# A change to a kernel

A Trainium2 kernel in raw Bass. Each change is traced through the code before it is run; then its result is given, and at the end why.

## The inputs

From the reference program:

~~~python
kernel_name = 'mk_conv_seq_d2_conv_nchw192_914bc8'
~~~

The reference program's inputs, by name, type and shape:

~~~text
x: float32 [8, 192, 64, 64]
L0_conv_ln_w: float32 [192]
L0_conv_ln_b: float32 [192]
L0_conv_in_proj_w: float32 [384, 192]
L0_conv_conv_w: float32 [192, 1, 3, 3]
L0_conv_conv_b: float32 [192]
L0_conv_x_proj_w: float32 [4, 20, 192]
L0_conv_dt_proj_w: float32 [4, 192, 12]
L0_conv_dt_proj_b: float32 [4, 192]
L0_conv_A_log: float32 [4, 192, 4]
L0_conv_Ds: float32 [4, 192]
L0_conv_out_norm_w: float32 [192]
L0_conv_out_norm_b: float32 [192]
L0_conv_out_proj_w: float32 [192, 192]
L1_conv_g_w: float32 [96, 192]
L1_conv_g_b: float32 [96]
L1_conv_theta_w: float32 [96, 192]
L1_conv_theta_b: float32 [96]
L1_conv_phi_w: float32 [96, 192]
L1_conv_phi_b: float32 [96]
L1_conv_W_w: float32 [192, 96]
L1_conv_W_b: float32 [192]
~~~

## The kernel

This version passes the check below. Parts that the changes do not touch are left out, as marked.

~~~python
from contextlib import ExitStack
import numpy as np
import concourse.bass as bass
from concourse import mybir
F32 = mybir.dt.float32
F32R = mybir.dt.float32r
ALU = mybir.AluOpType
ACT = mybir.ActivationFunctionType
AX = mybir.AxisListType
B, C, HH, WW = 8, 192, 64, 64
L = HH * WW
P = 128
R = C - P
NS, RANK, K = 4, 12, 4
O = 96
T = 512
NCH = L // T
RPC = T // WW
NX = RANK + 2 * NS
NT = NS + NS // 2
NP = NT // 2
LO = 32
PW = WW + 2
G = K * NCH
MT = L // P
MP = MT // 2
NU = 4 * NCH
ALOG_MAX = 85.0
V_LNW, V_LNB, V_CB, V_DS, V_ONW, V_ONB, V_WB = 0, 2, 4, 6, 14, 16, 18
V_A, V_TAP, V_TB, V_PB, NV = 20, 44, 62, 63, 64
def build(nc, nb, x, vec, w_in, w_x, w_dt, sel, fold, ident, w_out, w_att, gb, w_w, out):
    xr = x.rearrange("b c h w -> b c (h w)")
    outr = out.rearrange("b c h w -> b c (h w)")
    ctx = ExitStack()
    with ctx:
        def sb(name, shape, dt=F32, where=ctx):
            return where.enter_context(nc.sbuf_tensor(name, shape, dt))
        def sem(name):
            return ctx.enter_context(nc.semaphore(name))
        pad0 = sb("pad0", [P, PW * PW])
        pad1 = sb("pad1", [P, PW * PW])
        gate = sb("gate", [P, 2, L])
# ... lines 43 to 48 left out
        ctx.push(kx)
        vecs = sb("vecs", [P, NV])
        negA = sb("negA", [P, K * NT])
        dsum = sb("dsum", [P, 2])
        eps = sb("eps", [P, 1])
        win0 = sb("win0", [P, 4 * P])
        win1 = sb("win1", [R, 4 * P])
        wx0 = sb("wx0", [P, K * 64])
        wx1 = sb("wx1", [P, K * 64])
        wdt = sb("wdt", [NX + 1, K * 2 * P])
        selr = sb("selr", [64, NT * P], F32R)
        foldw = sb("foldw", [P, R])
        eye = sb("eye", [P, P])
        skip0 = sb("skip0", [P, P])
        skip1 = sb("skip1", [P, R])
        avg = sb("avg", [P, P])
        wo0 = sb("wo0", [P, C])
        wo1 = sb("wo1", [R, C])
        wa0 = sb("wa0", [P, 3 * O])
        wa1 = sb("wa1", [R, 3 * O])
        gbr = sb("gbr", [1, O])
        ww = sb("ww", [O, C])
        ones = sb("ones", [P, P])
        padi = [pad0[:, :].rearrange("p (h w) -> p h w", w=PW), pad1[:, :].rearrange("p (h w) -> p h w", w=PW)]
        Y = [pad0, pad1]
        def chunk(t, c, order, lo=0, hi=P):
            if order == 0:
                return t[lo:hi, bass.ds(c * T, T)].rearrange("p (a b) -> p a b", b=WW)
            return t[lo:hi, 0:L].rearrange("p (h w) -> p w h", w=WW)[:, bass.ds(c * RPC, RPC), :]
        def flat(ap):
            return ap.rearrange("p (a b) -> p a b", b=WW)
        vx = ExitStack()
        gth = sb("gth", [P, MT, O + 1], F32R, where=vx)
        gtl = sb("gtl", [P, MT, O + 1], F32R, where=vx)
        thf = sb("thf", [O, T], where=vx)
        thc = [[sb(f"thc{q}{i}", [O + 1, T], F32R, where=vx) for i in range(2)] for q in range(2)]
        mx = sb("mx", [P, 4, NU // 4], where=vx)
        lnx = ExitStack()
        xa = sb("xa", [P, 2, T], where=lnx)
        xb = sb("xb", [R, 2, T], where=lnx)
        da = sb("da", [P, T], where=lnx)
        db = sb("db", [R, T], where=lnx)
        sqa = sb("sqa", [P, T], where=lnx)
        sqb = sb("sqb", [R, T], where=lnx)
        lnv = sb("lnv", [P, T], where=lnx)
        rstd = sb("rstd", [P, T], where=lnx)
        na = sb("na", [P, T], where=lnx)
        nb_ = sb("nb", [R, T], where=lnx)
        oa = sb("oa", [P, T], where=lnx)
        ob = sb("ob", [R, T], where=lnx)
        yt = sb("yt", [R, 2, T], where=lnx)
        phf = sb("phf", [O, T], where=lnx)
        zs = sb("zs", [P, 2, T], where=lnx)
        cs = sb("cs", [P, 2, T], where=lnx)
        lnx.close()
        aty = ExitStack()
        pf = sb("pf", [P, 2, 2, T], where=aty)
# ... lines 106 to 127 left out
        ps = ctx.enter_context(nc.psum_tensor("ps", [P, 8, T], F32))
        rows = [nc.dram_tensor(f"rows{i}", [NS, T], F32, kind="Internal").ap() for i in range(2)]
        s_load = sem("s_load")
        stage_done = sem("stage_done")
        mark = sem("mark")
        stages = 4
        def barrier(eng, b, n):
            eng.sem_inc(mark, 1)
            eng.drain().then_inc(stage_done, 1)
            eng.wait_ge(stage_done, b * (5 * stages) + (5 * (n + 1) + 5))
            eng.sem_inc(mark, 1)
        S = {n: sem(n) for n in (
            "consts_set", "dsum_set", "borders_set", "scan_set", "att_set", "thc_set", "mx_link",
            "x_loaded0", "x_loaded1", "x_free", "mean_ready", "dev_ready", "sq_ready", "var_ready", "rstd_ready",
            "scaled", "norm_ready", "z_ready", "xc_ready", "zs_ready", "gate_ready", "tap_ready",
            "conv_link", "conv_ready", "cs_ready", "u_ready",
            "xdbl_ready", "xd_ready", "xhi_ready", "xlo_ready", "dtpre_ready", "soft_ready", "res_ready", "sp_ready",
            "dt_ready", "du_ready", "dA_ready", "rows_saved", "b_loaded0", "b_loaded1", "cbc_ready", "dbu_ready", "scan_link",
            "hc_ready", "summed", "y0_added", "y1_added", "zero_h",
            "yt_ready", "mix_link", "gated_ready", "mixed", "x1_ready", "phi_ready", "phf_ready", "phh_ready", "phl_ready",
            "gt_ready", "gth_ready", "gtl_ready",
            "theta_ready", "thf_ready", "thh_ready", "thl_ready", "top_ready", "top_read", "nmx_ready", "shift_ready",
            "thc_ready", "st_ready", "pf_ready", "ph_ready", "pl_ready", "pv_ready", "yraw_ready", "den_ready", "inv_link", "rden_ready",
            "rb_ready", "yn_ready", "wy_ready", "fin_ready", "out_stored")}
        block = ctx.enter_context(nc.Block())
        LOADS = [(vecs[:, :], vec), (win0[:, :], w_in[0:P]), (win1[:, :], w_in[P:C]), (wx0[:, :], w_x[0:P]), (wx1[:, :], w_x[P:2 * P]),
                 (wdt[:, :], w_dt), (foldw[:, :], fold), (eye[:, :], ident), (wo0[:, :], w_out[0:P]), (wo1[:, :], w_out[P:C]),
                 (wa0[:, :], w_att[0:P]), (wa1[:, :], w_att[P:C]), (gbr[:, :], gb), (ww[:, :], w_w), (gate[0:64, 0, 0:12 * P], sel)]
        NL = 16 * len(LOADS)
        def run_chunks(eng, b, body):
            def place(k, n):
                k, n = k + n // NCH, n % NCH
                return (k, n if k < 2 else NCH - 1 - n) if 0 <= k < K else None
            for k in range(K):
                for n in range(NCH):
                    body(k, n % 2, b * G + (k * NCH + n), place(k, n - 1), place(k, n), place(k, n + 1), place(k, n + 2))
        def run_project(eng, step):
            step(-1, 1, "n")
            step(0, 0, "np")
            step(1, 1, "np")
            step(2, 0, "npc")
            with eng.Fori(0, (NCH - 4) // 2) as cc:
                for e in range(2):
                    step(cc * 2 + (3 + e), (3 + e) % 2, "npcu")
            step(NCH - 1, 1, "pcu")
            step(NCH, 0, "cu")
            step(NCH + 1, 1, "cu")
            step(NCH + 2, 0, "u")
        def run_mix(eng, step):
            step(-1, 1, "n")
            step(0, 0, "np")
            with eng.Fori(0, (NCH - 4) // 2) as cc:
                for e in range(2):
                    step(cc * 2 + (1 + e), (1 + e) % 2, "np")
            step(NCH - 3, 1, "np")
            step(NCH - 2, 0, "np")
            step(NCH - 1, 1, "p")
# ... lines 185 to 190 left out
        TOPS = [0] + [2] * 7 + [3] * 6 + [0] * 2
        FIRST_TOP = [sum(TOPS[:m]) for m in range(MP)]
        assert sum(TOPS) == NU
        LAG = 2
        DEN_AT, RB_AT, WY_AT, WR_AT = 3, 4, 7, 9
        @block.sync
        def _(sp):
            for dst, src in LOADS:
                sp.dma_start(dst, src).then_inc(s_load, 16)
            sp.wait_ge(s_load, NL)
            barrier(sp, 0, -1)
            with sp.Fori(0, nb) as b:
                def loads(n):
                    with sp.Fori(0, NCH // 2) as cc:
                        for q in range(2):
                            i = (b * 2 + n) * NCH + cc * 2 + q
                            sp.wait_ge(S["x_free"], i + 1)
                            sl = bass.ds((cc * 2 + q) * T, T)
                            sp.dma_start(xa[:, q, :], xr[b, 0:P, sl]).then_inc(S[f"x_loaded{q}"], 16)
                            sp.dma_start(xb[:, q, :], xr[b, P:C, sl]).then_inc(S[f"x_loaded{q}"], 16)
                loads(0)
                barrier(sp, b, 0)
                def body(k, par, g, before, now, nxt, after):
                    sp.wait_ge(S["xd_ready"], g + 1)
                    sp.wait_ge(S["dbu_ready"], g * NP + 1)
                    sp.dma_start(rows[par], xd[RANK:RANK + NS, :]).then_inc(S["rows_saved"], 16)
                    sp.wait_ge(S["rows_saved"], g * 16 + 32)
                    whole = rows[par].rearrange("n t -> (n t)").unsqueeze(0).to_broadcast([P, NS * T])
                    sp.dma_start(bs[par][:, 0:2, :, :].rearrange("p q e t -> p (q e t)"), whole).then_inc(S[f"b_loaded{par}"], 16)
                    for half in range(2):
                        part = rows[par].rearrange("(e w) t -> w e t", w=2)[half:half + 1].to_broadcast([R, 2, T])
                        sp.dma_start(bs[par][half * R:half * R + R, 2, :, :], part).then_inc(S[f"b_loaded{par}"], 16)
                run_chunks(sp, b, body)
                barrier(sp, b, 1)
                loads(1)
                barrier(sp, b, 2)
                with sp.Fori(0, NCH) as c:
                    sp.wait_ge(S["fin_ready"], (b * NCH + c) * 2 + 4)
                    sl = bass.ds(c * T, T)
                    sp.dma_start(outr[b, 0:P, sl], fa[:, 0, :]).then_inc(S["out_stored"], 16)
                    sp.dma_start(outr[b, P:C, sl], fa[0:R, 1, :]).then_inc(S["out_stored"], 16)
                sp.wait_ge(S["out_stored"], b * (32 * NCH) + (32 * NCH + 32))
                barrier(sp, b, 3)
        @block.tensor
        def _(pe):
            mm = pe.matmul
            barrier(pe, 0, -1)
            def mean_of(bank, a, r, s):
                mm(ps[:, bank, :], avg[:, :], a, start=True, stop=False)
                mm(ps[:, bank, :], avg[0:R, :], r, start=False, stop=True).then_inc(S[s], 1)
            with pe.Fori(0, nb) as b:
                def two(bank, part):
                    w0 = slice(part * P, part * P + P)
                    mm(ps[:, bank, :], win0[:, w0], na[:, :], start=True, stop=False)
                    return mm(ps[:, bank, :], win1[:, w0], nb_[:, :], start=False, stop=True)
                def step(c, par, which):
                    i, j = b * NCH + c, b * NCH + (c + 1)
                    n = (b * 2) * NCH + (c + 1)
                    q = 1 - par
                    if "n" in which:
                        pe.wait_ge(S[f"x_loaded{q}"], (b * 2) * (16 * NCH) + (c + 1 - q) * 16 + 32)
                        mean_of(0, xa[:, q, :], xb[:, q, :], "mean_ready")
                    if "p" in which:
                        pe.wait_ge(S["norm_ready"], i * 2 + 4)
                        pe.wait_ge(S["gate_ready"], i + 1)
                        two(4, 2)
                        two(5, 3).then_inc(S["z_ready"], 1)
                    if "n" in which:
                        pe.wait_ge(S["sq_ready"], n * 2 + 2)
                        mean_of(1, sqa[:, :], sqb[:, :], "var_ready")
                    if "p" in which:
                        pe.wait_ge(S["tap_ready"], i * 2 + 2)
                        two(2, 0)
                        two(3, 1).then_inc(S["xc_ready"], 1)
                run_project(pe, step)
                barrier(pe, b, 0)
                def xdbl(k, c, g):
                    pe.wait_ge(S["xlo_ready"], g + 1)
                    order = k % 2
                    mm(flat(ps[0:64, 0, :]), wx0[:, k * 64:k * 64 + 64], chunk(u[:, 0], c, order), start=True, stop=False,
                       skip_group_check=True)
                    mm(flat(ps[0:64, 0, :]), wx1[:, k * 64:k * 64 + 64], chunk(u[:, 1], c, order), start=False,
                       stop=True, skip_group_check=True).then_inc(S["xdbl_ready"], 1)
# ... lines 274 to 312 left out
                def body(k, par, g, before, now, nxt, after):
                    if after:
                        xdbl(*after, g + 2)
                    if before:
                        sum_rest(*before, g - 1)
                    spread(1, par, g)
                    if after:
                        dtproj(after[0], g + 2)
                    sum_first(*now, g)
                    spread(2, par, g)
                    sum_second(g)
                    if nxt:
                        spread(0, 1 - par, g + 1)
# ... lines 326 to 331 left out
                run_chunks(pe, b, body)
                sum_rest(K - 1, 0, g_0 + G - 1)
                barrier(pe, b, 1)
                i_0 = b * NCH
                def theta_of(xa_, xb_):
                    mm(ps[0:O, 7, :], wa0[:, 0:O], xa_, start=True, stop=False)
                    mm(ps[0:O, 7, :], wa1[:, 0:O], xb_, start=False, stop=True).then_inc(S["theta_ready"], 1)
                def top(j, i, par, t, m, bank):
                    if j == 0:
                        pe.wait_ge(S["thh_ready"], i + 1)
                    pe.wait_ge(S["top_read"], i * NU + (j + 1))
                    mm(ps[:, bank, :], thc[par][0][0:O, t * P:(t + 1) * P], phh[0:O, bass.ds(m * T, T)],
                       start=True, stop=True).then_inc(S["top_ready"], 1)
                def early_top(c, t):
                    m = c - 1
                    if t == 0:
                        pe.wait_ge(S["phh_ready"], i_0 + c)
                        pe.wait_ge(S["thh_ready"], i_0 + 1)
                    pe.wait_ge(S["top_read"], i_0 * NU + m * 4 + (t + 1))
                    mm(ps[:, 6 + t % 2, :], thc[0][0][0:O, t * P:(t + 1) * P], phh[0:O, bass.ds(m * T, T)],
                       start=True, stop=True).then_inc(S["top_ready"], 1)
                def step(c, par, which):
                    i, j = b * NCH + c, b * NCH + (c + 1)
                    n = (b * 2 + 1) * NCH + (c + 1)
                    q = 1 - par
                    if "n" in which:
                        pe.wait_ge(S["yt_ready"], j + 1)
                        mean_of(0, pad0[:, bass.ds((c + 1) * T, T)], yt[:, q, :], "mean_ready")
                    if "p" in which:
                        pe.wait_ge(S["gated_ready"], i * 2 + 4)
                        for bank, lo, hi in ((2, 0, P), (3, P, C)):
                            mm(ps[0:hi - lo, bank, :], wo0[:, lo:hi], oa[:, :], start=True, stop=False)
                            m = mm(ps[0:hi - lo, bank, :], wo1[:, lo:hi], ob[:, :], start=False, stop=True)
                        m.then_inc(S["mixed"], 1)
                    if "n" in which:
                        pe.wait_ge(S["sq_ready"], n * 2 + 2)
                        mean_of(1, sqa[:, :], sqb[:, :], "var_ready")
                    early = "p" in which and not (isinstance(c, int) and c == 0)
                    if early:
                        early_top(c, 0)
                        early_top(c, 1)
                    if "p" in which:
                        pe.wait_ge(S["x1_ready"], i * 2 + 2)
                        pe.wait_ge(S["phl_ready"], i + 1)
                        mm(ps[0:O, 4, :], wa0[:, O:2 * O], na[:, :], start=True, stop=False)
                        mm(ps[0:O, 4, :], wa1[:, O:2 * O], nb_[:, :], start=False, stop=True)\
                            .then_inc(S["phi_ready"], 1)
                        if not early:
                            theta_of(na[:, :], nb_[:, :])
                        pe.wait_ge(S["gtl_ready"], i + 1)
                        for t in range(T // P):
                            dst = ps[:, 5, t * P:t * P + O]
                            mm(dst, na[:, t * P:(t + 1) * P], wa0[:, 2 * O:3 * O], start=True, stop=False)
                            mm(dst, nb_[:, t * P:(t + 1) * P], wa1[:, 2 * O:3 * O], start=False, stop=False)
                            m = mm(dst, ones[0:1, :], gbr[:, :], start=False, stop=True)
                        m.then_inc(S["gt_ready"], 1)
                    if early:
                        early_top(c, 2)
                        early_top(c, 3)
                run_mix(pe, step)
                barrier(pe, b, 2)
                def theta(c, i, before):
                    if before:
                        pe.wait_ge(S["fin_ready"], i * 2 - 2)
                    theta_of(pad0[:, bass.ds(c * T, T)], pad1[0:R, bass.ds(c * T, T)])
                def shift(i):
# ... lines 398 to 488 left out
        def _(act):
            A = act.activation
            act.preload_act_table_set("natural_log_exp_and_others")
            act.wait_ge(s_load, NL)
            A(selr[:, :], gate[0:64, 0, NT * P:2 * NT * P], ACT.Copy)
            act.wait_ge(S["consts_set"], 1)
            A(negA[:, :], negA[:, :], ACT.Exp).then_inc(S["consts_set"], 1)
            barrier(act, 0, -1)
            with act.Fori(0, nb) as b:
                def squares(n):
                    act.wait_ge(S["dev_ready"], n * 2 + 2)
                    A(sqa[:, :], da[:, :], ACT.Square).then_inc(S["sq_ready"], 1)
                    A(sqb[:, :], db[:, :], ACT.Square).then_inc(S["sq_ready"], 1)
                def deviation(n):
                    act.wait_ge(S["var_ready"], n + 1)
                    A(lnv[:, :], ps[:, 1, :], ACT.Ln, bias=eps[:, :]).then_inc(S["rstd_ready"], 1)
                    act.wait_ge(S["rstd_ready"], n * 2 + 1)
                    A(rstd[:, :], lnv[:, :], ACT.Exp, scale=-0.5).then_inc(S["rstd_ready"], 1)
                def sigmoid(dst, src, name, at):
                    A(dst, src, ACT.Exp, scale=-1.0).then_inc(S[name], 1)
                    act.wait_ge(S[name], at + 1)
                    A(dst, dst, ACT.Ln, bias=1.0).then_inc(S[name], 1)
                    act.wait_ge(S[name], at + 2)
                    A(dst, dst, ACT.Exp, scale=-1.0).then_inc(S[name], 1)
                def step(c, par, which):
                    i, j = b * NCH + c, b * NCH + (c + 1)
                    n = (b * 2) * NCH + (c + 1)
                    if "n" in which:
                        squares(n)
                    if "u" in which:
                        w = b * NCH + (c - 3)
                        act.wait_ge(S["conv_ready"], w * 2 + 2)
                        act.wait_ge(S["u_ready"], w + 1)
                        sigmoid(cs[:, :, :], u[:, :, bass.ds((c - 3) * T, T)], "cs_ready", w * 3)
                    if "p" in which:
                        act.wait_ge(S["z_ready"], i + 1)
                        act.wait_ge(S["gate_ready"], i + 1)
                        sigmoid(zs[:, :, :], ps[:, 4:6, :], "zs_ready", i * 3)
                    if "n" in which:
                        deviation(n)
                    if "p" in which:
                        act.wait_ge(S["xc_ready"], i + 1)
                        for r in range(2):
                            A(padi[r][:, bass.ds(c * RPC + 1, RPC), 1:1 + WW], flat(ps[:, 2 + r, :]), ACT.Copy)
                        for r in range(2):
                            A(u[:, r, bass.ds(c * T, T)], ps[:, 2 + r, :], ACT.Identity,
                              bias=vecs[:, V_CB + r:V_CB + r + 1],
                              scale=vecs[:, V_TAP + 9 * r + 4:V_TAP + 9 * r + 5]).then_inc(S["tap_ready"], 1)
                run_project(act, step)
                barrier(act, b, 0)
# ... lines 539 to 571 left out
                def body(k, par, g, before, now, nxt, after):
                    s = g * NP
                    decay(k, 1, 0, s + 1, par, g)
                    if after:
                        copy_xd(g + 2)
                    decay(k, 1, 1, s + 1, par, g)
                    if before:
                        add_y1(*before, g - 1)
                    decay(k, 2, 0, s + 2, par, g)
                    if after:
                        soft_abs(g + 2)
                    decay(k, 2, 1, s + 2, par, g)
                    if after:
                        soft_exp(g + 2)
                    if nxt:
                        decay(nxt[0], 0, 0, s + 3, 1 - par, g + 1)
                        decay(nxt[0], 0, 1, s + 3, 1 - par, g + 1)
                    if after:
                        copy_high(par, g + 2)
                        soft_log(par, g + 2)
                    add_y0(*now, g)
# ... lines 593 to 608 left out
                def split_theta(i, par):
                    act.wait_ge(S["theta_ready"], i + 1)
                    A(thf[:, :], ps[0:O, 7, :], ACT.Identity, bias=vecs[0:O, V_TB:V_TB + 1])\
                        .then_inc(S["thf_ready"], 1)
                    act.wait_ge(S["thf_ready"], i + 1)
                    A(thc[par][0][0:O, :], thf[:, :], ACT.Copy).then_inc(S["thh_ready"], 1)
                def copy_rem(c, q):
                    A(yt[:, q, :], pad1[R:P, bass.ds(c * T, T)], ACT.Copy).then_inc(S["yt_ready"], 1)
                def step(c, par, which):
                    i, j = b * NCH + c, b * NCH + (c + 1)
                    n = (b * 2 + 1) * NCH + (c + 1)
                    if "n" in which:
                        squares(n)
                        deviation(n)
                    if "p" in which:
                        act.wait_ge(S["x1_ready"], i * 2 + 2)
                        A(pad0[:, bass.ds(c * T, T)], na[:, :], ACT.Copy)
                        A(pad1[0:R, bass.ds(c * T, T)], nb_[:, :], ACT.Copy)
                        act.wait_ge(S["phi_ready"], i + 1)
                        A(phf[:, :], ps[0:O, 4, :], ACT.Identity, bias=vecs[0:O, V_PB:V_PB + 1])\
                            .then_inc(S["phf_ready"], 1)
                        act.wait_ge(S["phf_ready"], i + 1)
                        A(phh[0:O, bass.ds(c * T, T)], phf[:, :], ACT.Copy).then_inc(S["phh_ready"], 1)
                        if not isinstance(c, int) or c + 2 < NCH:
                            copy_rem(c + 2, par)
                        act.wait_ge(S["gt_ready"], i + 1)
                        A(gth[:, bass.ds(c * 4, 4), 0:O], ps[:, 5, :].rearrange("p (t n) -> p t n", n=P)[:, :, 0:O],
                          ACT.Copy).then_inc(S["gth_ready"], 1)
                        act.wait_ge(S["phl_ready"], i + 2)
                        if isinstance(c, int) and c == 0:
                            split_theta(i, 0)
# ... lines 640 to 643 left out
                def take_shift(i, par):
                    act.wait_ge(S["thl_ready"], i + 1)
                    act.wait_ge(S["shift_ready"], i + 1)
                    A(thc[par][0][O:O + 1, :], ps[O:O + 1, 7, :], ACT.Copy).then_inc(S["thc_ready"], 1)
                def read_sum(i):
                    act.wait_ge(S["pv_ready"], i * MP + (MP + 2))
                    act.wait_ge(S["yn_ready"], i + 1)
                    A(yraw[:, :], ps[0:O + 1, 4, :], ACT.Copy).then_inc(S["yraw_ready"], 1)
                i_0 = b * NCH
                def attend(c, par, before, nxt):
                    i = i_0 + c
                    for mp in range(MP):
# ... lines 656 to 667 left out
                        act.wait_ge(S["pv_ready"], s + 1)
                        A(ph[:, mp % 2, :, :], pf[:, mp % 2, :, :], ACT.Copy).then_inc(S["ph_ready"], 1)
                act.wait_ge(S["thc_set"], b * 2 + 2)
                take_shift(i_0, 0)
                run_attend(act, attend)
                read_sum(i_0 + (NCH - 1))
                barrier(act, b, 3)
        @block.gpsimd
        def _(pool):
            pool.wait_ge(s_load, NL)
            pool.memset(avg[:, :], 1.0 / C)
            pool.memset(ones[:, :], 1.0)
            pool.memset(eps[:, :], 1e-5)
            barrier(pool, 0, -1)
            with pool.Fori(0, nb) as b:
                for t in padi:
                    for edge in (t[:, 0:1, :], t[:, PW - 1:PW, :], t[:, 1:PW - 1, 0:1], t[:, 1:PW - 1, PW - 1:PW]):
                        m = pool.memset(edge, 0.0)
                        m.then_inc(S["borders_set"], 1)
                def step(c, par, which):
                    j = b * NCH + (c + 1)
                    if "u" in which:
                        w = b * NCH + (c - 3)
                        pool.wait_ge(S["cs_ready"], w * 3 + 3)
                        sl = bass.ds((c - 3) * T, T)
                        pool.tensor_tensor(u[:, :, sl], u[:, :, sl], cs[:, :, :], ALU.mult).then_inc(S["u_ready"], 1)
                    if "n" in which:
                        pool.wait_ge(S["scaled"], j * 2 + 2)
                        if "p" in which:
                            pool.wait_ge(S["xc_ready"], j)
                        pool.sem_inc(mark, 1)
                        pool.tensor_scalar(na[:, :], da[:, :], vecs[:, V_LNW:V_LNW + 1], vecs[:, V_LNB:V_LNB + 1],
                                           ALU.mult, ALU.add).then_inc(S["norm_ready"], 1)
                        pool.tensor_scalar(nb_[:, :], db[:, :], vecs[0:R, V_LNW + 1:V_LNW + 2],
                                           vecs[0:R, V_LNB + 1:V_LNB + 2], ALU.mult, ALU.add)\
                            .then_inc(S["norm_ready"], 1)
                run_project(pool, step)
                barrier(pool, b, 0)
                def residue(par, g):
                    pool.wait_ge(S["res_ready"], g + 1)
# ... lines 708 to 716 left out
                def drive(q, s, par, g):
                    if q == 0:
                        pool.wait_ge(S[f"b_loaded{par}"], (g - par) * 24 + 48)
                    pool.wait_ge(S["scan_link"], s * 2 + 2)
                    r = 0 if 2 * q < NS else 1
                    pool.tensor_tensor(dbu[:, q, :, :], bs[par][:, q, :, :],
                                       du[:, r:r + 1, :].to_broadcast([P, 2, T]), ALU.mult).then_inc(S["dbu_ready"], 1)
                def body(k, par, g, before, now, nxt, after):
                    if nxt:
                        residue(1 - par, g + 1)
                        times_u(*nxt, 1 - par, g + 1)
                        for q in range(NP):
                            drive(q, (g + 1) * NP + q, 1 - par, g + 1)
                g_0 = b * G
                residue(0, g_0)
                times_u(0, 0, 0, g_0)
                for q in range(NP):
                    drive(q, g_0 * NP + q, 0, g_0)
                run_chunks(pool, b, body)
                barrier(pool, b, 1)
                for n, (t, v) in enumerate(((phh[O:O + 1, :], 1.0), (phl[O:O + 1, :], 0.0), (gth[:, :, O:O + 1], 1.0),
                                            (gtl[:, :, O:O + 1], 0.0))):
                    pool.memset(t.bitcast(F32), v).then_inc(S["att_set"], 1)
                    pool.wait_ge(S["att_set"], b * 4 + (n + 1))
                    pool.sem_inc(mark, 1)
                barrier(pool, b, 2)
                barrier(pool, b, 3)
        @block.vector
        def _(dve):
            TT, TS, STT = dve.tensor_tensor, dve.tensor_scalar, dve.scalar_tensor_tensor
            dve.wait_ge(s_load, NL)
            TS(negA[:, :], vecs[:, V_A:V_A + K * NT], ALOG_MAX, None, ALU.min).then_inc(S["consts_set"], 1)
            for r in range(2):
                dve.tensor_reduce(dsum[:, r:r + 1], vecs[:, V_DS + 4 * r:V_DS + 4 * r + 4], AX.X, ALU.add)\
                    .then_inc(S["dsum_set"], 1)
            dve.wait_ge(S["dsum_set"], 2)
            TS(skip0[:, :], eye[:, :], dsum[:, 0:1], None, ALU.mult)
            TS(skip1[R:P, :], eye[R:P, R:P], dsum[R:P, 1:2], None, ALU.mult)
            dve.wait_ge(S["consts_set"], 2)
            TS(negA[:, :], negA[:, :], -1.0, None, ALU.mult)
            for name, n in (("x_free", 2), ("fin_ready", 2), ("gated_ready", 2), ("norm_ready", 2), ("gate_ready", 1), ("tap_ready", 2), ("u_ready", 1),
# ... lines 758 to 766 left out
            with dve.Fori(0, nb) as b:
                def deviate(n, srca, srcb):
                    dve.wait_ge(S["mean_ready"], n + 1)
                    TT(da[:, :], srca, ps[:, 0, :], ALU.subtract).then_inc(S["dev_ready"], 1)
                    TT(db[:, :], srcb, ps[0:R, 0, :], ALU.subtract).then_inc(S["dev_ready"], 1)
                FIRST_TAPS = 7
                def convolve(c, part):
# ... lines 774 to 784 left out
                def step(c, par, which):
                    i, j = b * NCH + c, b * NCH + (c + 1)
                    n = (b * 2) * NCH + (c + 1)
                    q = 1 - par
                    if "n" in which:
                        dve.wait_ge(S["norm_ready"], j * 2 + 2)
                        deviate(n, xa[:, q, :], xb[:, q, :])
                        dve.wait_ge(S["dev_ready"], n * 2 + 2)
                        dve.sem_inc(S["x_free"], 1)
                    if "c" in which:
                        dve.wait_ge(S["borders_set"], b * 8 + 8)
                        if isinstance(c, int) and c > NCH:
                            dve.wait_ge(S["tap_ready"], (b * NCH + (c - 2)) * 2 + 4)
                        else:
                            dve.wait_ge(S["tap_ready"], (b * NCH + (c - 1)) * 2 + 4)
                        convolve(c - 2, 0)
                    if "n" in which:
                        dve.wait_ge(S["rstd_ready"], n * 2 + 2)
                        TT(da[:, :], da[:, :], rstd[:, :], ALU.mult).then_inc(S["scaled"], 1)
                        TT(db[:, :], db[:, :], rstd[0:R, :], ALU.mult).then_inc(S["scaled"], 1)
                    if "p" in which:
                        dve.wait_ge(S["zs_ready"], i * 3 + 3)
                        TT(gate[:, :, bass.ds(c * T, T)], ps[:, 4:6, :], zs[:, :, :], ALU.mult)\
                            .then_inc(S["gate_ready"], 1)
                    if "c" in which:
                        convolve(c - 2, 1)
# ... lines 811 to 815 left out
                dve.sem_inc(S["scan_set"], 1)
# ... lines 817 to 820 left out
                def residue(g):
                    dve.wait_ge(S["soft_ready"], g * 4 + 3)
                    STT(ze[:, :, :], ze[:, :, :], -1.0, za[:, :, :], ALU.add, ALU.subtract).then_inc(S["res_ready"], 1)
                def softplus(par, g):
                    dve.wait_ge(S["sp_ready"], g + 1)
# ... lines 826 to 841 left out
                def body(k, par, g, before, now, nxt, after):
                    for q in range(NP):
                        s = g * NP + q
                        scans(k, q, s)
                        times_c(q, s)
                        if q == 0 and nxt:
                            softplus(1 - par, g + 1)
                    if after:
                        low_half(par, g + 2)
                        residue(g + 2)
                    if nxt and nxt[0] != k:
                        end = T - 1 if nxt[0] < 2 else 0
                        dve.wait_ge(S["hc_ready"], g * NP + (NP + 3))
                        dve.sem_inc(mark, 1)
                        dve.memset(h[:, :, end:end + 1], 0.0).then_inc(S["zero_h"], 1)
                        dve.wait_ge(S["zero_h"], b * (K + 1) + (k + 3))
                        dve.sem_inc(mark, 1)
# ... lines 859 to 866 left out
                i_0 = b * NCH
                dve.memset(mx[:, :, 0:1], -3.0e38).then_inc(S["mx_link"], 1)
                def low_theta(i, par):
                    dve.wait_ge(S["thh_ready"], i + 1)
                    TT(thc[par][1][0:O, :], thf[:, :], thc[par][0][0:O, :].bitcast(F32), ALU.subtract)\
                        .then_inc(S["thl_ready"], 1)
                def early_top(m, t, col, bank):
                    dve.wait_ge(S["top_ready"], i_0 * NU + m * 4 + (t + 1))
                    dve.tensor_reduce(mx[:, t, col:col + 1], ps[:, bank, :], AX.X, ALU.max).then_inc(S["top_read"], 1)
                def step(c, par, which):
                    i, j = b * NCH + c, b * NCH + (c + 1)
                    n = (b * 2 + 1) * NCH + (c + 1)
                    if "n" in which:
                        dve.wait_ge(S["gated_ready"], j * 2 + 2)
                        deviate(n, pad0[:, bass.ds((c + 1) * T, T)], yt[:, 1 - par, :])
                    if "p" in which:
                        dve.wait_ge(S["mixed"], i + 1)
                        dve.wait_ge(S[f"x_loaded{par}"], (b * 2 + 1) * (16 * NCH) + (c - par) * 16 + 32)
                        dve.wait_ge(S["gtl_ready"], i + 1)
                        TT(na[:, :], ps[:, 2, :], xa[:, par, :], ALU.add).then_inc(S["x1_ready"], 1)
                        TT(nb_[:, :], ps[0:R, 3, :], xb[:, par, :], ALU.add).then_inc(S["x1_ready"], 1)
                        dve.wait_ge(S["x1_ready"], i * 2 + 2)
                        dve.sem_inc(S["x_free"], 1)
                        early = not (isinstance(c, int) and c == 0)
                        if early:
                            early_top(c - 1, 0, 1 + par, 6)
                            early_top(c - 1, 1, 1 + par, 7)
                    if "n" in which:
                        dve.wait_ge(S["rstd_ready"], n * 2 + 2)
                        at = j * 4
                        link(TT(da[:, :], da[:, :], rstd[:, :], ALU.mult), "mix_link", at + 1)
                        link(TT(db[:, :], db[:, :], rstd[0:R, :], ALU.mult), "mix_link", at + 2)
                        link(TS(da[:, :], da[:, :], vecs[:, V_ONW:V_ONW + 1], vecs[:, V_ONB:V_ONB + 1],
                                ALU.mult, ALU.add), "mix_link", at + 3)
                        link(TS(db[:, :], db[:, :], vecs[0:R, V_ONW + 1:V_ONW + 2], vecs[0:R, V_ONB + 1:V_ONB + 2],
                                ALU.mult, ALU.add), "mix_link", at + 4)
                        sl = bass.ds((c + 1) * T, T)
                        TT(oa[:, :], da[:, :], gate[:, 0, sl], ALU.mult).then_inc(S["gated_ready"], 1)
                        TT(ob[:, :], db[:, :], gate[0:R, 1, sl], ALU.mult).then_inc(S["gated_ready"], 1)
                    if "p" in which:
                        sl = bass.ds(c * T, T)
                        dve.wait_ge(S["phh_ready"], i + 1)
                        TT(phl[0:O, sl], phf[:, :], phh[0:O, sl].bitcast(F32), ALU.subtract)\
                            .then_inc(S["phl_ready"], 1)
                        dve.wait_ge(S["gth_ready"], i + 1)
                        gs = bass.ds(c * 4, 4)
                        TT(gtl[:, gs, 0:O], ps[:, 5, :].rearrange("p (t n) -> p t n", n=P)[:, :, 0:O],
                           gth[:, gs, 0:O].bitcast(F32), ALU.subtract).then_inc(S["gtl_ready"], 1)
                        if early:
                            early_top(c - 1, 2, 1 + par, 6)
                            early_top(c - 1, 3, 1 + par, 7)
                            dve.wait_ge(S["top_read"], i_0 * NU + c * 4 + 2)
                            dve.wait_ge(S["mx_link"], i_0 + c)
                            TT(mx[:, :, 0:1], mx[:, :, 0:1], mx[:, :, 1 + par:2 + par], ALU.max)\
                                .then_inc(S["mx_link"], 1)
                        else:
                            low_theta(i, 0)
                run_mix(dve, step)
                barrier(dve, b, 2)
                def top(j, i):
                    dve.wait_ge(S["top_ready"], i * NU + (j + 1))
                    t, m = j // (NU // 4), j % (NU // 4)
                    dve.tensor_reduce(mx[:, t, m:m + 1], ps[:, 5 + j % 2, :], AX.X, ALU.max)\
                        .then_inc(S["top_read"], 1)
                def negate(i, first=False):
                    dve.wait_ge(S["top_read"], i * NU + NU + 2)
                    if first:
                        dve.wait_ge(S["mx_link"], i + NCH)
                        dve.tensor_reduce(nmx[:, :], mx[:, :, 0:4], AX.X, ALU.max, negate=True)\
                            .then_inc(S["nmx_ready"], 1)
# ... lines 937 to 994 left out
def kernel(x, L0_conv_ln_w, L0_conv_ln_b, L0_conv_in_proj_w, L0_conv_conv_w, L0_conv_conv_b, L0_conv_x_proj_w,
# ... lines 996 to 1000 left out
    vec = np.zeros((P, NV), np.float32)
# ... lines 1002 to 1008 left out
    ds, al, cw = f(L0_conv_Ds), f(L0_conv_A_log), f(L0_conv_conv_w).reshape(C, 9)
# ... lines 1010 to 1019 left out
    w_in = np.concatenate([wi[:, :P], rem2(wi[:, :C]), wi[:, C:C + P], rem2(wi[:, C:])], 1)
    xp, dp, db = f(L0_conv_x_proj_w), f(L0_conv_dt_proj_w), f(L0_conv_dt_proj_b)
    w_x = np.zeros((2 * P, K * 64), np.float32)
    w_dt = np.zeros((NX + 1, K * 2 * P), np.float32)
    for k in range(K):
        w_x[:C, 64 * k:64 * k + NX] = w_x[:C, 64 * k + LO:64 * k + LO + NX] = xp[k].T
        both = np.concatenate([dp[k].T, np.zeros((2 * NS, C), np.float32), db[k][None]], 0)
        w_dt[:, 2 * k * P:(2 * k + 1) * P], w_dt[:, (2 * k + 1) * P:(2 * k + 2) * P] = both[:, :P], rem2(both)
    sel = np.zeros((64, 2 * NT, P), np.float32)
# ... lines 1029 to 1044 left out
    aps = [nc.dram_tensor(n, a.shape, F32, kind="ExternalInput").ap() for n, a in arrays.items()]
    res = nc.dram_tensor("out", [_nb, C, HH, WW], F32, kind="ExternalOutput").ap()
# ... lines 1047 to 1051 left out
~~~

## The check

Each version is built for the chip and then run in the instruction-level simulator with its race detector on. The run must end, and the outputs must be finite and agree with the reference within bounds. A version can fail by a data race, a semaphore race, a deadlock, NaN or inf, wrong values, a read of memory that it has not written, or a refusal by the build. The simulator fills memory that was never written with NaN and refuses most reads of bytes that still belong to an earlier tile. The race detector takes semaphore waits and drains, with what follows from them, as order. Queue order serves between TensorE's matmuls and transposes, except in the row-tile case below; on another engine it does not order a compute instruction's write after an earlier compute instruction's read, whatever the distance. It also counts as data races, when nothing orders them, two engines on one PSUM bank and 32-partition quadrant, reads included; two matmuls from different row tiles of one tiling mode into one bank and quadrant; and two Pool instructions in which different Q7 cores both read or both write the same 16 partitions, the cores being counted from each operand's start partition. A wait on an engine's compute instruction covers its earlier compute instructions. Most reads of SBUF or PSUM bytes last written under another tensor's name are refused, padding included.

## Change 1, to the kernel above

~~~diff
--- before.py
+++ after.py
@@ -52,7 +52,7 @@
         dsum = sb("dsum", [P, 2])
         eps = sb("eps", [P, 1])
         win0 = sb("win0", [P, 4 * P])
-        win1 = sb("win1", [R, 4 * P])
+        win1 = sb("win1", [P, 4 * P])
         wx0 = sb("wx0", [P, K * 64])
         wx1 = sb("wx1", [P, K * 64])
         wdt = sb("wdt", [NX + 1, K * 2 * P])
@@ -62,11 +62,10 @@
         skip0 = sb("skip0", [P, P])
         skip1 = sb("skip1", [P, R])
         avg = sb("avg", [P, P])
-        wo0 = sb("wo0", [P, C])
-        wo1 = sb("wo1", [R, C])
+        wo0 = sb("wo0", [P, 2 * P])
+        wo1 = sb("wo1", [P, 2 * P])
         wa0 = sb("wa0", [P, 3 * O])
-        wa1 = sb("wa1", [R, 3 * O])
-        gbr = sb("gbr", [1, O])
+        wa1 = sb("wa1", [P, 3 * O])
         ww = sb("ww", [O, C])
         ones = sb("ones", [P, P])
         padi = [pad0[:, :].rearrange("p (h w) -> p h w", w=PW), pad1[:, :].rearrange("p (h w) -> p h w", w=PW)]
@@ -85,18 +84,18 @@
         mx = sb("mx", [P, 4, NU // 4], where=vx)
         lnx = ExitStack()
         xa = sb("xa", [P, 2, T], where=lnx)
-        xb = sb("xb", [R, 2, T], where=lnx)
+        xb = sb("xb", [P, 2, T], where=lnx)
         da = sb("da", [P, T], where=lnx)
         db = sb("db", [R, T], where=lnx)
         sqa = sb("sqa", [P, T], where=lnx)
-        sqb = sb("sqb", [R, T], where=lnx)
+        sqb = sb("sqb", [P, T], where=lnx)
         lnv = sb("lnv", [P, T], where=lnx)
         rstd = sb("rstd", [P, T], where=lnx)
         na = sb("na", [P, T], where=lnx)
-        nb_ = sb("nb", [R, T], where=lnx)
+        nb_ = sb("nb", [P, T], where=lnx)
         oa = sb("oa", [P, T], where=lnx)
-        ob = sb("ob", [R, T], where=lnx)
-        yt = sb("yt", [R, 2, T], where=lnx)
+        ob = sb("ob", [P, T], where=lnx)
+        yt = sb("yt", [P, 2, T], where=lnx)
         phf = sb("phf", [O, T], where=lnx)
         zs = sb("zs", [P, 2, T], where=lnx)
         cs = sb("cs", [P, 2, T], where=lnx)
@@ -137,7 +136,7 @@
             eng.wait_ge(stage_done, b * (5 * stages) + (5 * (n + 1) + 5))
             eng.sem_inc(mark, 1)
         S = {n: sem(n) for n in (
-            "consts_set", "dsum_set", "borders_set", "scan_set", "att_set", "thc_set", "mx_link",
+            "pads_set", "rows_zero", "row_one", "consts_set", "dsum_set", "borders_set", "scan_set", "att_set", "thc_set", "mx_link",
             "x_loaded0", "x_loaded1", "x_free", "mean_ready", "dev_ready", "sq_ready", "var_ready", "rstd_ready",
             "scaled", "norm_ready", "z_ready", "xc_ready", "zs_ready", "gate_ready", "tap_ready",
             "conv_link", "conv_ready", "cs_ready", "u_ready",
@@ -150,9 +149,9 @@
             "thc_ready", "st_ready", "pf_ready", "ph_ready", "pl_ready", "pv_ready", "yraw_ready", "den_ready", "inv_link", "rden_ready",
             "rb_ready", "yn_ready", "wy_ready", "fin_ready", "out_stored")}
         block = ctx.enter_context(nc.Block())
-        LOADS = [(vecs[:, :], vec), (win0[:, :], w_in[0:P]), (win1[:, :], w_in[P:C]), (wx0[:, :], w_x[0:P]), (wx1[:, :], w_x[P:2 * P]),
-                 (wdt[:, :], w_dt), (foldw[:, :], fold), (eye[:, :], ident), (wo0[:, :], w_out[0:P]), (wo1[:, :], w_out[P:C]),
-                 (wa0[:, :], w_att[0:P]), (wa1[:, :], w_att[P:C]), (gbr[:, :], gb), (ww[:, :], w_w), (gate[0:64, 0, 0:12 * P], sel)]
+        LOADS = [(vecs[:, :], vec), (win0[:, :], w_in[0:P]), (win1[0:R, :], w_in[P:C]), (wx0[:, :], w_x[0:P]), (wx1[:, :], w_x[P:2 * P]),
+                 (wdt[:, :], w_dt), (foldw[:, :], fold), (eye[:, :], ident), (wo0[:, 0:C], w_out[0:P]), (wo1[0:R, 0:C], w_out[P:C]),
+                 (wa0[:, :], w_att[0:P]), (wa1[0:R, :], w_att[P:C]), (wa1[R:R + 1, 2 * O:3 * O], gb), (ww[:, :], w_w), (gate[0:64, 0, 0:12 * P], sel)]
         NL = 16 * len(LOADS)
         def run_chunks(eng, b, body):
             def place(k, n):
@@ -195,6 +194,7 @@
         DEN_AT, RB_AT, WY_AT, WR_AT = 3, 4, 7, 9
         @block.sync
         def _(sp):
+            sp.wait_ge(S["pads_set"], 4)
             for dst, src in LOADS:
                 sp.dma_start(dst, src).then_inc(s_load, 16)
             sp.wait_ge(s_load, NL)
@@ -207,7 +207,7 @@
                             sp.wait_ge(S["x_free"], i + 1)
                             sl = bass.ds((cc * 2 + q) * T, T)
                             sp.dma_start(xa[:, q, :], xr[b, 0:P, sl]).then_inc(S[f"x_loaded{q}"], 16)
-                            sp.dma_start(xb[:, q, :], xr[b, P:C, sl]).then_inc(S[f"x_loaded{q}"], 16)
+                            sp.dma_start(xb[0:R, q, :], xr[b, P:C, sl]).then_inc(S[f"x_loaded{q}"], 16)
                 loads(0)
                 barrier(sp, b, 0)
                 def body(k, par, g, before, now, nxt, after):
@@ -237,7 +237,7 @@
             barrier(pe, 0, -1)
             def mean_of(bank, a, r, s):
                 mm(ps[:, bank, :], avg[:, :], a, start=True, stop=False)
-                mm(ps[:, bank, :], avg[0:R, :], r, start=False, stop=True).then_inc(S[s], 1)
+                mm(ps[:, bank, :], avg[:, :], r, start=False, stop=True).then_inc(S[s], 1)
             with pe.Fori(0, nb) as b:
                 def two(bank, part):
                     w0 = slice(part * P, part * P + P)
@@ -262,6 +262,8 @@
                         pe.wait_ge(S["tap_ready"], i * 2 + 2)
                         two(2, 0)
                         two(3, 1).then_inc(S["xc_ready"], 1)
+                pe.wait_ge(S["rows_zero"], b * 8 + 3)
+                pe.wait_ge(S["row_one"], b * 2 + 1)
                 run_project(pe, step)
                 barrier(pe, b, 0)
                 def xdbl(k, c, g):
@@ -335,7 +337,7 @@
                 i_0 = b * NCH
                 def theta_of(xa_, xb_):
                     mm(ps[0:O, 7, :], wa0[:, 0:O], xa_, start=True, stop=False)
-                    mm(ps[0:O, 7, :], wa1[:, 0:O], xb_, start=False, stop=True).then_inc(S["theta_ready"], 1)
+                    mm(ps[0:O, 7, :], wa1[0:R, 0:O], xb_, start=False, stop=True).then_inc(S["theta_ready"], 1)
                 def top(j, i, par, t, m, bank):
                     if j == 0:
                         pe.wait_ge(S["thh_ready"], i + 1)
@@ -359,9 +361,9 @@
                         mean_of(0, pad0[:, bass.ds((c + 1) * T, T)], yt[:, q, :], "mean_ready")
                     if "p" in which:
                         pe.wait_ge(S["gated_ready"], i * 2 + 4)
-                        for bank, lo, hi in ((2, 0, P), (3, P, C)):
-                            mm(ps[0:hi - lo, bank, :], wo0[:, lo:hi], oa[:, :], start=True, stop=False)
-                            m = mm(ps[0:hi - lo, bank, :], wo1[:, lo:hi], ob[:, :], start=False, stop=True)
+                        for bank, lo, hi in ((2, 0, P), (3, P, 2 * P)):
+                            mm(ps[:, bank, :], wo0[:, lo:hi], oa[:, :], start=True, stop=False)
+                            m = mm(ps[:, bank, :], wo1[:, lo:hi], ob[:, :], start=False, stop=True)
                         m.then_inc(S["mixed"], 1)
                     if "n" in which:
                         pe.wait_ge(S["sq_ready"], n * 2 + 2)
@@ -373,21 +375,22 @@
                     if "p" in which:
                         pe.wait_ge(S["x1_ready"], i * 2 + 2)
                         pe.wait_ge(S["phl_ready"], i + 1)
-                        mm(ps[0:O, 4, :], wa0[:, O:2 * O], na[:, :], start=True, stop=False)
-                        mm(ps[0:O, 4, :], wa1[:, O:2 * O], nb_[:, :], start=False, stop=True)\
+                        mm(ps[:, 4, :], wa0[:, O:O + P], na[:, :], start=True, stop=False)
+                        mm(ps[:, 4, :], wa1[:, O:O + P], nb_[:, :], start=False, stop=True)\
                             .then_inc(S["phi_ready"], 1)
                         if not early:
-                            theta_of(na[:, :], nb_[:, :])
+                            theta_of(na[:, :], nb_[0:R, :])
                         pe.wait_ge(S["gtl_ready"], i + 1)
                         for t in range(T // P):
                             dst = ps[:, 5, t * P:t * P + O]
                             mm(dst, na[:, t * P:(t + 1) * P], wa0[:, 2 * O:3 * O], start=True, stop=False)
-                            mm(dst, nb_[:, t * P:(t + 1) * P], wa1[:, 2 * O:3 * O], start=False, stop=False)
-                            m = mm(dst, ones[0:1, :], gbr[:, :], start=False, stop=True)
+                            m = mm(dst, nb_[:, t * P:(t + 1) * P], wa1[:, 2 * O:3 * O], start=False, stop=True)
                         m.then_inc(S["gt_ready"], 1)
                     if early:
                         early_top(c, 2)
                         early_top(c, 3)
+                pe.wait_ge(S["rows_zero"], b * 8 + 8)
+                pe.wait_ge(S["row_one"], b * 2 + 2)
                 run_mix(pe, step)
                 barrier(pe, b, 2)
                 def theta(c, i, before):
@@ -498,7 +501,7 @@
                 def squares(n):
                     act.wait_ge(S["dev_ready"], n * 2 + 2)
                     A(sqa[:, :], da[:, :], ACT.Square).then_inc(S["sq_ready"], 1)
-                    A(sqb[:, :], db[:, :], ACT.Square).then_inc(S["sq_ready"], 1)
+                    A(sqb[0:R, :], db[:, :], ACT.Square).then_inc(S["sq_ready"], 1)
                 def deviation(n):
                     act.wait_ge(S["var_ready"], n + 1)
                     A(lnv[:, :], ps[:, 1, :], ACT.Ln, bias=eps[:, :]).then_inc(S["rstd_ready"], 1)
@@ -613,7 +616,7 @@
                     act.wait_ge(S["thf_ready"], i + 1)
                     A(thc[par][0][0:O, :], thf[:, :], ACT.Copy).then_inc(S["thh_ready"], 1)
                 def copy_rem(c, q):
-                    A(yt[:, q, :], pad1[R:P, bass.ds(c * T, T)], ACT.Copy).then_inc(S["yt_ready"], 1)
+                    A(yt[0:R, q, :], pad1[R:P, bass.ds(c * T, T)], ACT.Copy).then_inc(S["yt_ready"], 1)
                 def step(c, par, which):
                     i, j = b * NCH + c, b * NCH + (c + 1)
                     n = (b * 2 + 1) * NCH + (c + 1)
@@ -623,7 +626,7 @@
                     if "p" in which:
                         act.wait_ge(S["x1_ready"], i * 2 + 2)
                         A(pad0[:, bass.ds(c * T, T)], na[:, :], ACT.Copy)
-                        A(pad1[0:R, bass.ds(c * T, T)], nb_[:, :], ACT.Copy)
+                        A(pad1[0:R, bass.ds(c * T, T)], nb_[0:R, :], ACT.Copy)
                         act.wait_ge(S["phi_ready"], i + 1)
                         A(phf[:, :], ps[0:O, 4, :], ACT.Identity, bias=vecs[0:O, V_PB:V_PB + 1])\
                             .then_inc(S["phf_ready"], 1)
@@ -674,12 +677,23 @@
                 barrier(act, b, 3)
         @block.gpsimd
         def _(pool):
+            for t in (win1, wo0, wo1, wa1):
+                pool.memset(t[:, :], 0.0).then_inc(S["pads_set"], 1)
             pool.wait_ge(s_load, NL)
             pool.memset(avg[:, :], 1.0 / C)
             pool.memset(ones[:, :], 1.0)
             pool.memset(eps[:, :], 1e-5)
             barrier(pool, 0, -1)
+            def zero_rows(n, one, tiles):
+                for t in tiles:
+                    pool.memset(t, 0.0).then_inc(S["rows_zero"], 1)
+                pool.wait_ge(S["rows_zero"], n)
+                pool.sem_inc(mark, 1)
+                pool.memset(nb_[R:R + 1, :], 1.0).then_inc(S["row_one"], 1)
+                pool.wait_ge(S["row_one"], one)
+                pool.sem_inc(mark, 1)
             with pool.Fori(0, nb) as b:
+                zero_rows(b * 8 + 3, b * 2 + 1, (xb[R:P, :, :], sqb[R:P, :], nb_[R:P, :]))
                 for t in padi:
                     for edge in (t[:, 0:1, :], t[:, PW - 1:PW, :], t[:, 1:PW - 1, 0:1], t[:, 1:PW - 1, PW - 1:PW]):
                         m = pool.memset(edge, 0.0)
@@ -698,7 +712,7 @@
                         pool.sem_inc(mark, 1)
                         pool.tensor_scalar(na[:, :], da[:, :], vecs[:, V_LNW:V_LNW + 1], vecs[:, V_LNB:V_LNB + 1],
                                            ALU.mult, ALU.add).then_inc(S["norm_ready"], 1)
-                        pool.tensor_scalar(nb_[:, :], db[:, :], vecs[0:R, V_LNW + 1:V_LNW + 2],
+                        pool.tensor_scalar(nb_[0:R, :], db[:, :], vecs[0:R, V_LNW + 1:V_LNW + 2],
                                            vecs[0:R, V_LNB + 1:V_LNB + 2], ALU.mult, ALU.add)\
                             .then_inc(S["norm_ready"], 1)
                 run_project(pool, step)
@@ -734,6 +748,7 @@
                     drive(q, g_0 * NP + q, 0, g_0)
                 run_chunks(pool, b, body)
                 barrier(pool, b, 1)
+                zero_rows(b * 8 + 8, b * 2 + 2, (yt[R:P, :, :], sqb[R:P, :], nb_[R:P, :], ob[R:P, :], xb[R:P, :, :]))
                 for n, (t, v) in enumerate(((phh[O:O + 1, :], 1.0), (phl[O:O + 1, :], 0.0), (gth[:, :, O:O + 1], 1.0),
                                             (gtl[:, :, O:O + 1], 0.0))):
                     pool.memset(t.bitcast(F32), v).then_inc(S["att_set"], 1)
@@ -788,7 +803,7 @@
                     q = 1 - par
                     if "n" in which:
                         dve.wait_ge(S["norm_ready"], j * 2 + 2)
-                        deviate(n, xa[:, q, :], xb[:, q, :])
+                        deviate(n, xa[:, q, :], xb[0:R, q, :])
                         dve.wait_ge(S["dev_ready"], n * 2 + 2)
                         dve.sem_inc(S["x_free"], 1)
                     if "c" in which:
@@ -878,13 +893,13 @@
                     n = (b * 2 + 1) * NCH + (c + 1)
                     if "n" in which:
                         dve.wait_ge(S["gated_ready"], j * 2 + 2)
-                        deviate(n, pad0[:, bass.ds((c + 1) * T, T)], yt[:, 1 - par, :])
+                        deviate(n, pad0[:, bass.ds((c + 1) * T, T)], yt[0:R, 1 - par, :])
                     if "p" in which:
                         dve.wait_ge(S["mixed"], i + 1)
                         dve.wait_ge(S[f"x_loaded{par}"], (b * 2 + 1) * (16 * NCH) + (c - par) * 16 + 32)
                         dve.wait_ge(S["gtl_ready"], i + 1)
                         TT(na[:, :], ps[:, 2, :], xa[:, par, :], ALU.add).then_inc(S["x1_ready"], 1)
-                        TT(nb_[:, :], ps[0:R, 3, :], xb[:, par, :], ALU.add).then_inc(S["x1_ready"], 1)
+                        TT(nb_[0:R, :], ps[0:R, 3, :], xb[0:R, par, :], ALU.add).then_inc(S["x1_ready"], 1)
                         dve.wait_ge(S["x1_ready"], i * 2 + 2)
                         dve.sem_inc(S["x_free"], 1)
                         early = not (isinstance(c, int) and c == 0)
@@ -902,7 +917,7 @@
                                 ALU.mult, ALU.add), "mix_link", at + 4)
                         sl = bass.ds((c + 1) * T, T)
                         TT(oa[:, :], da[:, :], gate[:, 0, sl], ALU.mult).then_inc(S["gated_ready"], 1)
-                        TT(ob[:, :], db[:, :], gate[0:R, 1, sl], ALU.mult).then_inc(S["gated_ready"], 1)
+                        TT(ob[0:R, :], db[:, :], gate[0:R, 1, sl], ALU.mult).then_inc(S["gated_ready"], 1)
                     if "p" in which:
                         sl = bass.ds(c * T, T)
                         dve.wait_ge(S["phh_ready"], i + 1)
~~~

### Trace

1. Hunks in order.
- `win1`, `wo1`, `wa1` grow to 128 partitions; `wo0`, `wo1` to 256 columns; `gbr` is removed.
- `xb`, `sqb`, `nb_`, `ob`, `yt` grow from R=64 to 128 partitions.
- New semaphores `pads_set`, `rows_zero`, `row_one`.
- LOADS fill sub-ranges; `gb` goes to `wa1[64:65, 192:288]`; still 15 loads.
- SP waits `pads_set >= 4`; the `xb` load is sliced to `0:R`.
- `mean_of` uses full `avg` in its second matmul.
- PE waits on `rows_zero` and `row_one` before `run_project` and `run_mix`.
- `theta_of` uses `wa1[0:R]`; mix banks 2, 3 and phi bank 4 write 128 partitions; the bias matmul is dropped from bank 5.
- ACT, Pool and DVE accesses are sliced to `0:R`.
- Pool memsets four weight tiles; `zero_rows` is called twice per batch.

2. Space. The allocator reserves bytes on all 128 partitions, so partition growth costs nothing. `wo0` and `wo1` add 2×256 B; `gbr` frees 384 B. Net +128 B per partition. The total cannot be formed, since lines 43-48 and 106-127 are left out.

3. Weight pads. Pool writes four different tensors, each `then_inc(pads_set, 1)`. SP waits for 4, the full count, before any DMA, so every load lands after the zeros. Pool then waits `s_load >= NL`, and NL = 240 is unchanged. No cycle: the memsets wait on nothing. `gb` had shape [1, 96], as `gbr` did; `wa1[64:65, 192:288]` is [1, 96] and is disjoint from the `wa1[0:64]` load. PE reads the weights after `barrier(pe, 0, -1)`, which SP joins after the `s_load` wait.

4. Counts of `rows_zero` and `row_one`. The first call has 3 tiles, the second 5, so 8 per batch. b=0: Pool waits for 3, then 8; b=1: 11, then 16. `row_one`: 1, 2, then 3, 4. PE waits for the same values. Could the wait for 3 be met by other increments? Pool is the only source, and each waited value is the last increment of its group. The next group's increments come after a barrier that PE joins only after its wait. For the `row_one` wait, one increment per call, same argument. Within `zero_rows`, the 1.0 memset on `nb_[64:65]` follows `wait_ge(rows_zero, n)`, so the zero write of that row is complete first.

5. Aliasing. `lnx.close()` frees these tiles for later stages, so the rows 64-127 must be rewritten under their own names each stage. Stage 0 call: for b=0 after `barrier(pool,0,-1)`, for later b after `barrier(pool,b-1,3)`, which orders it after the attend-stage users. Stage 2 call: after `barrier(pool,b,1)`, after the scan users. PE reads full-height in project: `xb` and `sqb` (`mean_of`), `nb_` (`two`); all three are in the first list. In mix: `yt`, `sqb` (`mean_of`), `ob`, `nb_`; all in the second list. `xb[R:P]` is zeroed in mix but nobody reads it there. Both `q` halves of `xb` and `yt` are covered by `[R:P, :, :]`.

6. Do the memsets collide with other engines in the same stage? SP writes `xb[0:R]`, ACT writes `sqb[0:R]` and `yt[0:R]`, DVE writes `nb_[0:R]`, `ob[0:R]`, Pool writes `nb_[0:R]`. All are partitions 0-63; the memsets touch 64-127. Readers outside PE are all sliced: `deviate` gets `xb[0:R]`, `yt[0:R]`; the ACT copy reads `nb_[0:R]`. The calls of `copy_rem` in lines 640-643 are left out; its body is sliced.

7. Pool core rule, cores counted from each operand's start partition. `memset(nb_[64:128])` writes partitions 64-79 by core 0; `memset(nb_[64:65])` also core 0, and they are ordered by the wait. The question is the unordered neighbours: `memset(xb[64:128])` has core 0 writing partitions 64-79, and the later border memsets on `padi` `t[:, ...]` have core 4 writing partitions 64-79 of another tensor. Between them stand `wait_ge(rows_zero, n)` and `wait_ge(row_one, one)`, so they are ordered. The three or five memsets inside the group all start at 64, same core mapping. Before the group: b=0, the `avg`/`ones`/`eps` memsets start at 0, separated by the drain in `barrier`; b≥1 and the second call likewise follow a barrier with `drain()`. After the second call, `phh[96:97]` is written by core 0, after the `row_one` wait. The four initial memsets all start at 0, as do `avg`, `ones`, `eps`. The waits close this.

8. Values.
- `mean_of`: `avg` is 1/192 on all rows; rows 64-127 of the moving operand are 0, so the sum is unchanged.
- `two`: `win1` rows 64-127 are 0; `nb_` row 64 is 1.0 times 0, finite, contributes 0.
- Mix bank 2: `wo1[64:128]` zero, `ob[64:128]` zero. Bank 3: columns 128-255; columns 192-255 are zero, so partitions 64-127 get 0; DVE reads `ps[0:R, 3]`.
- Phi: `wa0[:, 96:224]` fits in 288 columns. Outputs 0-95 use columns 96-191, where `wa1` row 64 is zero, so no bias leaks. Outputs 96-127 hold finite g values, unread by `ps[0:O, 4, :]`.
- g: `nb_` as stationary, row 64 = 1.0 times `gb`, rows 65-127 zero: the bias is added once, as before. `nb_` row 64 is not overwritten within the stage after its 1.0 memset, since the Pool and DVE producers there write `0:R`.
- Theta: `wa1[0:R, 0:96]` with 64-row operands `nb_[0:R]` and `pad1[0:R]`, the same shapes as before.

9. PSUM growth. Bank 3 quadrants 2-3 and bank 4 quadrant 3 are newly written in mix. In the printed mix code, other engines touch bank 3 only at `ps[0:R, 3]` and bank 4 only at `ps[0:O, 4]`. Earlier readers of those banks belong to stages behind `barrier(b,1)`, later ones behind `barrier(b,2)`. The existing waits hold for the old quadrants: the bank 3 write for chunk i waits on `gated_ready`, which DVE raises after its bank 3 read of chunk i-1; bank 4 waits `phl_ready >= i+1`, downstream of ACT's read. Each group opens with `start=True`; in bank 5 each t-group finishes before the next start clears the bits, and the data stay. The remaining 64-row matmul in `theta_of` starts at row 0 and writes bank 7; `early_top` uses rows 0-95 from row 0, unchanged by the diff. No new row tile at another position appears, and the K=1 matmul is gone.

10. Deadlock. PE's new waits depend on Pool, whose `zero_rows` waits only on itself after a barrier all engines pass. Pool's later work is only delayed. Uses of `wa1`, `wo*` or `gbr` in left-out lines are not visible; `theta` calls `theta_of`, which is sliced.

11. Weighing. No fault is found in the printed lines. The riskiest new access is PE's read of rows 64-127 of the aliased `yt`, `sqb`, `ob`, `nb_` in mix; it is closed by `zero_rows(b * 8 + 8, ...)` after `barrier(pool, b, 1)` and by `pe.wait_ge(S["rows_zero"], b * 8 + 8)` with the `row_one` wait. The open risks are the extra 128 B of SBUF and shifted aliasing. The forecast is a pass.

Verdict before the run: it passes the check (chance of passing: 80 in 100).

### Result

The version passed the check. It also gave the right result on a Trainium2 chip.

## Why change 1 passed

A near version failed with a data race:

~~~text
RaceCondition: Serialization hazard (Pool instruction with Q7 core 0 writing SBUF partitions 64-79 then Pool instruction with Q7 core 4 writing SBUF partitions 64-79): the earlier instruction is Pool instruction #6 and engine Pool is only synchronized with Pool instructions through #4 when the current instruction issues; two Q7 cores both reading, or both writing, the same 16 SBUF partitions at the same time can corrupt data and hang the Pool engine (seen on trn2 hardware). Make the Pool engine wait for the earlier instruction's completion before it issues the current one.
Earlier instruction:
I-8182 :  PL Memset out=[dt.float32@wo1_set+16384:[[256, 64], [1, 256]]] mode=Const constant=0 
[cut]
~~~

From that version to this one (the hunks that bear on the fault; 3 others are left out):

~~~diff
--- before.py
+++ after.py
@@ -196,8 +195,6 @@
         @block.sync
         def _(sp):
+            sp.wait_ge(S["pads_set"], 4)
             for dst, src in LOADS:
-                sp.dma_start(dst, src).then_inc(s_load, 16)
-            sp.wait_ge(S["pads_set"], 1)
-            for dst, src in LATE:
                 sp.dma_start(dst, src).then_inc(s_load, 16)
             sp.wait_ge(s_load, NL)
@@ -681,7 +678,6 @@
         @block.gpsimd
         def _(pool):
-            for t in (win1[R:P, :], wo1[R:P, :], wo0[:, C:2 * P], wo1[0:R, C:2 * P], wa1[R:P, :]):
-                m = pool.memset(t, 0.0)
-            m.then_inc(S["pads_set"], 1)
+            for t in (win1, wo0, wo1, wa1):
+                pool.memset(t[:, :], 0.0).then_inc(S["pads_set"], 1)
             pool.wait_ge(s_load, NL)
             pool.memset(avg[:, :], 1.0 / C)
@@ -695,6 +691,8 @@
                 pool.sem_inc(mark, 1)
                 pool.memset(nb_[R:R + 1, :], 1.0).then_inc(S["row_one"], 1)
+                pool.wait_ge(S["row_one"], one)
+                pool.sem_inc(mark, 1)
             with pool.Fori(0, nb) as b:
-                zero_rows(b * 8 + 3, (xb[R:P, :, :], sqb[R:P, :], nb_[R:P, :]))
+                zero_rows(b * 8 + 3, b * 2 + 1, (xb[R:P, :, :], sqb[R:P, :], nb_[R:P, :]))
                 for t in padi:
                     for edge in (t[:, 0:1, :], t[:, PW - 1:PW, :], t[:, 1:PW - 1, 0:1], t[:, 1:PW - 1, PW - 1:PW]):
~~~

The weak place is the Pool core rule, stated in the check and in the message: two unordered Pool instructions must not have different Q7 cores writing the same 16 partitions, cores counted from the start partition.

The near version issued its pad memsets with no waits and mixed starts. I-8182 is `wo1[R:P, :]` (offset 16384 = 64 × 256), so core 0 writes partitions 64-79. The later instruction is cut. It is likely the next one, `wo0[:, C:2 * P]`, which starts at 0, so core 4 writes 64-79.

This version uses `pool.memset(t[:, :], 0.0)` on whole tiles, all starting at 0, so the core mapping agrees. The zeros now overlap the loaded ranges, and `sp.wait_ge(S["pads_set"], 4)` ahead of the loads orders them.

Memsets starting at 64 remain in `zero_rows`. Within a group they share a start, and a barrier drain precedes them. The waits on `rows_zero` and `row_one` separate them from the later memsets that start at 0 or 96. Dropping the `row_one` wait alone: not run.

On trn2 this has been seen to corrupt data and hang the engine, as the message says; no chip run of the near version is shown. The chip run of this version was right.

The trace in hindsight. Step 7 decided it: it applied the core rule to each unordered Pool neighbour and noted that the four initial memsets all start at 0. Step 3 closed their overlap with the loads. The counts hold: 15 loads, NL = 240, +128 B, `rows_zero` at 3, 8, 11, 16.

Step 11 ranked PE's read of the aliased rows as riskiest; the near run points to the pad memsets instead.

Step 9's bank 4 argument rested on the starting value of `phl_ready`, which is not printed. Steps 6 and 10 rested on left-out calls, and step 2 on an unformed total. The pass settles the doubts about space and shifted aliasing.

To carry over. When Pool memsets are added to zero padding rows, list each one's start partition and check that neighbours covering the same partitions share a start, if their bytes are disjoint, or have a completion wait or a drain between them. Where a whole tile is zeroed instead, check that the loads into it wait for the full count.
